# A change to a kernel

A Trainium2 kernel in raw Bass. Each change is traced through the code before it is run; then its result is given, and at the end why.

## The inputs

From the reference program:

~~~python
kernel_name = 'mk_gnn_ffn_d2_gnn_r8_2027c5'
~~~

The reference program's inputs, by name, type and shape:

~~~text
x: float32 [1250, 512]
src: int32 [41250]
dst: int32 [41250]
L0_gnn_wc: float32 [512, 512]
L0_gnn_wn: float32 [512, 512]
L0_gnn_bias: float32 [512]
L0_ffn_ln_g: float32 [512]
L0_ffn_ln_b: float32 [512]
L0_ffn_Wq: float32 [512, 512]
L0_ffn_Wk: float32 [512, 512]
L0_ffn_Wv: float32 [512, 512]
L0_ffn_Wo: float32 [512, 512]
L0_ffn_qn_g: float32 [64]
L0_ffn_kn_g: float32 [64]
L0_ffn_gate_W: float32 [512, 8]
L0_ffn_gate_b: float32 [8]
L0_ffn_W1: float32 [8, 512, 256]
L0_ffn_b1: float32 [8, 256]
L0_ffn_W2: float32 [8, 256, 512]
L0_ffn_b2: float32 [8, 512]
L1_gnn_W_self: float32 [512, 512]
L1_gnn_W_neigh: float32 [512, 512]
L1_gnn_bias: float32 [512]
L1_gnn_gamma: float32 [512]
L1_gnn_beta: float32 [512]
L1_ffn_pos_w: float32 [512, 1, 3]
L1_ffn_pos_b: float32 [512]
L1_ffn_qkv_w: float32 [1536, 512]
L1_ffn_qkv_b: float32 [1536]
L1_ffn_wo_w: float32 [512, 512]
L1_ffn_wo_b: float32 [512]
~~~

## The kernel

This version passes the check below. Parts that the changes do not touch are left out, as marked.

~~~python
from contextlib import ExitStack
import concourse.bass as bass
from concourse import mybir
F32 = mybir.dt.float32
F16 = mybir.dt.float16
F32R = mybir.dt.float32r
I32 = mybir.dt.int32
ALU = mybir.AluOpType
ACT = mybir.ActivationFunctionType
AX_X = mybir.AxisListType.X
P = 128
N = 1250
NT = (N + P - 1) // P
NP = NT * P
TAIL = N - (NT - 1) * P
D = 512
KD = D // P
H = 8
DH = D // H
# ... lines 20 to 44 left out
class Stage:
# ... lines 46 to 48 left out
    def signals(self, names):
        return [self.ctx.enter_context(self.nc.semaphore(f"{self.name}_{n}")) for n in names.split()]
# ... lines 51 to 54 left out
def load_consts(nc, m, io):
    with ExitStack() as ctx:
        s = Stage(nc, m, ctx, "ld")
        (s_zeroed, s_nodes, s_made, s_small) = s.signals(
# ... lines 59 to 71 left out
        def _(act):
            for vec, name in ((m.bias0, "L0_gnn_bias"), (m.bias1, "L1_gnn_bias"), (m.gamma1, "L1_gnn_gamma"),
                              (m.beta1, "L1_gnn_beta"), (m.wo_b, "L1_ffn_wo_b")):
                act.dma_start(vec[:, :], io[name].rearrange("(a d) -> a d", a=1).broadcast_to([P, D])
                              ).then_inc(s_small, 16)
            act.dma_start(m.v_b[:, :], io["L1_ffn_qkv_b"][2 * D:3 * D].rearrange("(a d) -> a d", a=1)
                          .broadcast_to([P, D])).then_inc(s_small, 16)
# ... lines 79 to 106 left out
def norm_scales(nc, m, twice=False):
    with ExitStack() as ctx:
        s = Stage(nc, m, ctx, "ns")
        (s_step, s_root) = s.signals(
# ... lines 111 to 121 left out
        def _(dve):
# ... lines 123 to 128 left out
            if twice:
                dve.tensor_tensor(tmp[:, 1, :], m.mv[:, :, 1], m.scale[:, :], ALU.mult).then_inc(s_step, 1)
                dve.wait_ge(s_step, n + 1)
                dve.tensor_tensor(tmp[:, 1, :], tmp[:, 1, :], m.scale[:, :], ALU.mult).then_inc(s_step, 1)
# ... lines 133 to 135 left out
                dve.tensor_tensor(m.scale[:, :], m.scale[:, :], tmp[:, 2, :], ALU.mult).then_inc(s_step, 1)
                n += 4
                dve.wait_ge(s_step, n)
            dve.scalar_tensor_tensor(out=m.shift[:, :], in0=m.mv[:, :, 0], scalar=-1.0, in1=m.scale[:, :],
                                     op0=ALU.mult, op1=ALU.mult)
def window(t):
    return min(max((t * SLOPE >> 6) - REACH, 0), N - WIN)
def count_edges(nc, m, io, ahead):
# ... lines 144 to 155 left out
    with ExitStack() as ctx:
        s = Stage(nc, m, ctx, "ce")
        (s_blank, s_edges, s_tiles, s_base, s_split, s_flag, s_turned, s_cols, s_lined, s_flagged, s_onehot, s_used,
         s_closed, s_drained, s_flipped, s_kept, s_shift) = s.signals(
            "blank edges tiles base split flag turned cols lined flagged onehot used closed drained flipped kept "
# ... lines 161 to 199 left out
        def _(dve):
# ... lines 201 to 204 left out
            dve.tensor_scalar(tile_i[:, :], tile_i[:, :], SLOPE, None, ALU.mult).then_inc(s_base, 1)
# ... lines 206 to 219 left out
            dve.scalar_tensor_tensor(out=key[:, 1, :, :], in0=key[:, 3, :, :], scalar=float(NT), in1=part[:, 1, :, :],
                                     op0=ALU.mult, op1=ALU.add).then_inc(s_split, 1)
            dve.scalar_tensor_tensor(out=key[:, 2, :, :], in0=raw[:, 1, :, :], scalar=float(NT), in1=part[:, 1, :, :],
                                     op0=ALU.mult, op1=ALU.add).then_inc(s_split, 1)
# ... lines 224 to 235 left out
            dve.wait_ge(s_turned, 1)
# ... lines 237 to 239 left out
            def one_hot(u, b_of, m_of, width):
                dve.tensor_scalar(hot_b[:, u, :], m.ruler[:, 0:P], b_of, None, ALU.is_equal)
                dve.tensor_scalar(hot_m[:, u, 0:width], m.ruler[:, 0:width], m_of, None, ALU.is_equal
# ... lines 243 to 258 left out
        def _(pe):
# ... lines 260 to 275 left out
            mm.then_inc(s_turned, 1)
# ... lines 277 to 330 left out
def node_rows(nc, m, xn, hi, lo):
    with ExitStack() as ctx:
        s = Stage(nc, m, ctx, "nr")
        (s_rows, s_high) = s.signals(
# ... lines 335 to 351 left out
def aggregate(nc, m, hi, lo, adj, agg, sums=None, spill=None):
    with ExitStack() as ctx:
        s = Stage(nc, m, ctx, "ag")
        (s_summed, s_kept_v, s_kept_a, s_spilled) = s.signals(
            "summed kept_v kept_a spilled")
# ... lines 357 to 364 left out
        def _(pe):
            with pe.Fori(0, NCH) as c:
                for f in range(KD):
                    pe.wait_ge(s_kept_a if f % 2 else s_kept_v, 2 * c + 1)
# ... lines 369 to 386 left out
        def _(act):
            for opened in (s_kept_a,):
                act.sem_inc(opened, 1)
            with act.Fori(0, NCH) as c:
                for f in (1, 3):
                    act.wait_ge(s_summed, KD * c + f + 1)
                    act.copy(agg[:, f, bass.ts(c, CH)], ps[:, f, 0:CH]).then_inc(s_kept_a, 1)
def graph_rows(nc, m, xn, agg, w_own, w_near, deg, bias, affine=None):
    with ExitStack() as ctx:
        s = Stage(nc, m, ctx, "gr")
        (s_inv, s_rows_in, s_near_in, s_cols, s_own_done, s_near_done, s_step, s_free_ps, s_free_t,
         s_root, s_passed) = s.signals(
            "inv rows_in near_in cols own_done near_done step free_ps free_t root passed")
        xs = s.sb("xs", [P, 2, D])
        near = s.sb("near", [P, 2, KD, P])
        xt = s.sb("xt", [P, 2, KD, P])
        hsum = s.sb("hsum", [P, 2, D])
# ... lines 404 to 406 left out
        inv = s.sb("inv", [P, NT])
# ... lines 408 to 452 left out
        def _(dve):
            for opened in (s_cols, s_free_ps):
                dve.sem_inc(opened, 1)
            dve.tensor_tensor(inv[:, :], deg[:, :], m.padded[:, :], ALU.add).then_inc(s_inv, 1)
            n = 1
            if affine:
                dve.wait_ge(s_inv, 1)
                dve.tensor_scalar(inv[:, :], inv[:, :], 1.0, None, ALU.max).then_inc(s_inv, 1)
                n = 2
            dve.wait_ge(s_inv, n)
            dve.reciprocal(inv[:, :], inv[:, :]).then_inc(s_inv, 1)
            dve.wait_ge(s_inv, n + 1)
            c = 9 if affine else 3
            with dve.Fori(0, NT // 2) as i:
                for u in range(2):
                    t = 2 * i + u
                    hs, x_t = hsum[:, u, :], m.X[:, bass.ds(t, 1), :]
                    dve.wait_ge(s_free_t, t + 2)
                    dve.wait_ge(s_own_done, 2 * i + 1)
                    dve.tensor_copy(xt[:, u, :, :], ps_t[:, u, :, :]).then_inc(s_cols, 1)
                    dve.wait_ge(s_near_done, t + 2)
                    dve.scalar_tensor_tensor(out=hs, in0=ps_n[:, u, :], scalar=inv[:, bass.ds(t, 1)],
                                             in1=bias[:, :], op0=ALU.mult, op1=ALU.add).then_inc(s_step, 1)
                    dve.wait_ge(s_own_done, t + 2)
                    dve.wait_ge(s_step, c * t + 1)
                    dve.tensor_tensor(hs, hs, ps_o[:, u, :], ALU.add).then_inc(s_step, 1)
                    dve.wait_ge(s_step, c * t + 2)
                    if affine:
                        dve.bn_stats(st[:, u, :], hs).then_inc(s_step, 1)
                        dve.wait_ge(s_step, c * t + 3)
                        dve.sem_inc(s_passed, 1)
                        dve.bn_aggr(mv[:, u, :], st[:, u, :]).then_inc(s_step, 1)
                        dve.wait_ge(s_root, t + 1)
                        dve.reciprocal(sc[:, u, 1:2], sc[:, u, 0:1]).then_inc(s_step, 1)
                        dve.wait_ge(s_step, c * t + 5)
                        dve.tensor_scalar(hs, hs, mv[:, u, 0:1], sc[:, u, 1:2],
                                          ALU.subtract, ALU.mult).then_inc(s_step, 1)
                        dve.wait_ge(s_step, c * t + 6)
                        dve.tensor_tensor(hs, hs, affine[0][:, :], ALU.mult).then_inc(s_step, 1)
                        dve.wait_ge(s_step, c * t + 7)
                        dve.tensor_tensor(hs, hs, affine[1][:, :], ALU.add).then_inc(s_step, 1)
                        dve.wait_ge(s_step, c * t + 8)
                    dve.tensor_tensor(x_t, x_t, hsum[:, u:u + 1, :], ALU.add).then_inc(s_step, 1)
                    dve.wait_ge(s_step, c * t + c)
                    dve.bn_stats(m.stats[:, bass.ds(t, 1), :], x_t).then_inc(s_free_ps, 1)
def turn_weights(nc, m, raws, outs):
    with ExitStack() as ctx:
        s = Stage(nc, m, ctx, "tw")
        (s_turned, s_kept) = s.signals(
            "turned kept")
        ps = s.psum("ps", [P, 2, KD, P])
        block = ctx.enter_context(nc.Block())
        work = [(raw, out, b) for raw, out in zip(raws, outs) for b in range(raw.shape[1])]
        @block.tensor
        def _(pe):
            for n, (raw, out, b) in enumerate(work):
                if n >= 2:
                    pe.wait_ge(s_kept, n - 1)
                for k in range(KD):
                    mm = pe.transpose(ps[:, n % 2, k, :], raw[:, b, k * P:(k + 1) * P], m.identf[:, :])
                mm.then_inc(s_turned, 1)
        @block.vector
        def _(dve):
            for n, (raw, out, b) in enumerate(work):
                dve.wait_ge(s_turned, n + 1)
                dve.tensor_copy(out[:, :, b * P:(b + 1) * P], ps[:, n % 2, :, :]).then_inc(s_kept, 1)
SEQ = [9, 0, 8, 1, 7, 2, 6, 3, 5, 4]
MATES = [(0, 2), (1, 3), (4, 6), (5, 7), (8, 9)]
LAG = 3
VLAG = 5
def causal_layer(nc, m, io, space, wqkv, gains, QO, KT, V, ahead):
    TN = H * NT
    HTS = VLAG + 2
    def width(t):
        return min((t + 1) * P, N)
    groups, before = [], [0]
    for n in range(TN):
        groups.append(pieces(width(SEQ[n % NT])))
        before.append(before[-1] + len(groups[-1]))
    kept_by, kept_upto = [], {"act": [], "dve": []}
    for n in range(TN):
        for g in range(len(groups[n])):
            who = "dve" if (g == 1 and SEQ[n % NT] >= 6) else "act"
            kept_by.append(who)
            for k in kept_upto:
                kept_upto[k].append((kept_upto[k][-1] if kept_upto[k] else 0) + (k == who))
    pairs = [(h * NT + a, h * NT + b) for h in range(H) for a, b in MATES]
    pair_of = {b: v for v, (a, b) in enumerate(pairs)}
    with ExitStack() as ctx:
        s = Stage(nc, m, ctx, "ca")
        (s_rows, s_turned_x, s_cols, s_gained, s_q_ps, s_k_ps, s_v_ps, s_sq, s_summed, s_root, s_inv, s_qn,
         s_qk_turned, s_qk_kept, s_v_kept, s_fetched_0, s_fetched_1, s_staged, s_staged_k, s_scored, s_masked,
         s_maxed, s_exp, s_inverse, s_probs, s_turned, s_kept_a, s_kept_d, s_weighed, s_o_a, s_o_d) = s.signals(
            "rows turned_x cols gained q_ps k_ps v_ps sq summed root inv qn qk_turned qk_kept v_kept fetched_0 "
            "fetched_1 staged staged_k scored masked maxed exp inverse probs turned kept_a kept_d weighed o_a o_d")
# ... lines 548 to 554 stand in the diff
        qs = space("qs", 92160, [P, 2, NP], F32R)
        kh = space("kh", 102400, [P, 2, NP], F32R)
        kl = space("kl", 112640, [P, 2, NP], F32R)
        qh = space("qh", 122880, [P, NP], F32R)
        ss = space("ss", 146816, [P, 3, 2, H])
        negm = space("negm", 147072, [P, TN])
        rsum = space("rsum", 147392, [P, TN])
        inv = space("inv", 147712, [P, TN])
        banks = s.psum("banks", [P, 8, BANK])
        block = ctx.enter_context(nc.Block())
        def ps_qk(t, n):
            return banks[:, 2 * (t % 2) + n, :]
        ps_x = banks[:, 4, :].rearrange("p (k c) -> p k c", k=KD)
        ps_v = banks[:, 7, :]
        def ps_r(n):
            return banks[:, 5 + n, :].rearrange("p (k c) -> p k c", k=KD)
        def logits(n):
            return (banks[:, 3:5, :] if n % 2 else banks[:, 0:3, :]).rearrange("p b c -> p (b c)")
        def ps_t(q):
            return banks[:, 5 + q % 2, :]
        ps_o = banks[:, 7, 0:P]
        def exps(n):
            return ex[n % 2][:, (n // 2) % 2, :]
        def turned(n):
            return pt[n % 2][:, (n // 2) % 2, :]
        @block.sync
        def _(sp):
            sp.wait_ge(s_qk_kept, 2 * NT)
            for h in range(H):
                i, half = h // 2, h % 2
                r = slice(half * DH, (half + 1) * DH)
                if h >= 2:
                    sp.wait_ge(s_scored, (h - 1) * NT)
                for arrived, rows in ((kl, KT), (qs, QO)):
                    for to in range(2):
                        sp.dma_start(arrived[to * DH:(to + 1) * DH, half:half + 1, :].bitcast(F32),
                                     rows[r, i:i + 1, :]).then_inc(s_fetched[half], 16)
                if h == 1:
                    sp.wait_ge(s_v_ps, NT)
                    for dst, src in ahead[1]:
                        sp.dma_start(dst, src).then_inc(ahead[0], 16)
            for half in range(2):
                sp.wait_ge(s_fetched[half], 64 * HP)
            sp.wait_ge(ahead[0], 16 * len(ahead[1]))
        @block.gpsimd
        def _(pool):
            upper, lower = slice(0, DH), slice(DH, P)
            def stage(h, step):
                half = h % 2
                if step == (2 if h == 0 else 0):
                    pool.wait_ge(s_fetched[half], 64 * (h // 2) + 64)
                if step == 0:
                    op = pool.tensor_copy(kh[:, half, :], kl[:, half, :].bitcast(F32))
                elif step == 1:
                    op = pool.tensor_tensor(kl[:, half, :], kl[:, half, :].bitcast(F32),
                                            kh[:, half, :].bitcast(F32), ALU.subtract)
                elif step == 2:
                    op = pool.tensor_copy(qh[lower, :], qs[lower, half, :].bitcast(F32))
                elif step == 3:
                    op = pool.tensor_tensor(qs[lower, half, :], qs[lower, half, :].bitcast(F32),
                                            qh[lower, :].bitcast(F32), ALU.subtract)
                else:
                    op = pool.tensor_copy(qs[upper, half, :], qs[upper, half, :].bitcast(F32))
                op.then_inc(s_staged, 1)
                pool.wait_ge(s_staged, 5 * h + step - 1)
            def normalise(n):
                w = width(SEQ[n % NT])
                pool.wait_ge(s_inverse, n + 1)
                pool.tensor_scalar(exps(n)[:, 0:w], exps(n)[:, 0:w], inv[:, n:n + 1], None, ALU.mult
                                   ).then_inc(s_probs, 1)
                pool.wait_ge(s_probs, n + 1)
            for step in (2, 3, 4):
                stage(0, step)
            for n in range(TN):
                normalise(n)
                h, idx = n // NT + 1, n % NT
                if h < H and 1 <= idx < 6:
                    stage(h, idx - 1)
        @block.tensor
        def _(pe):
            def turn_x(t):
                pe.wait_ge(s_rows, t + 1)
                if t:
                    pe.wait_ge(s_cols, t)
                for k in range(KD):
                    mm = pe.transpose(ps_x[:, k, :], hn[:, t % 2, k * P:(k + 1) * P], m.identf[:, :])
                mm.then_inc(s_turned_x, 1)
            def project(t, n, done):
                pe.wait_ge(s_cols, t + 1)
                if t >= 2:
                    pe.wait_ge(s_qn, 2 * (t - 2) + n + 1)
                for k in range(KD):
                    mm = pe.matmul(ps_qk(t, n), ht[:, t % HTS, k, :], wqkv[:, n, k, :],
                                   start=(k == 0), stop=(k == KD - 1))
                mm.then_inc(done, 1)
            def values(t):
                if t:
                    pe.wait_ge(s_v_kept, t)
                for k in range(KD):
                    mm = pe.matmul(ps_v, ht[:, t % HTS, k, :], wqkv[:, 2, k, :], start=(k == 0), stop=(k == KD - 1))
                mm.then_inc(s_v_ps, 1)
            def turn_qk(t):
                for n in range(2):
                    pe.wait_ge(s_qn, 2 * t + n + 1)
                    if t:
                        pe.wait_ge(s_qk_kept, 2 * (t - 1) + n + 1)
                    for k in range(KD):
                        mm = pe.transpose(ps_r(n)[:, k, :], qn[:, n, k * P:(k + 1) * P], m.identf[:, :])
                    mm.then_inc(s_qk_turned, 1)
            turn_x(0)
            for t in range(NT):
                project(t, 0, s_q_ps)
                if t:
                    turn_qk(t - 1)
                project(t, 1, s_k_ps)
                if t + 1 < NT:
                    turn_x(t + 1)
                if t >= VLAG:
                    values(t - VLAG)
            values(NT - VLAG)
            turn_qk(NT - 1)
            for t in range(NT - VLAG + 1, NT):
                values(t)
            def scores(n):
                h, idx = n // NT, n % NT
                half, t = h % 2, SEQ[idx]
                w_all = width(t)
                if h == 0:
                    pe.wait_ge(s_staged_k, 2)
                pe.wait_ge(s_staged, 5 * h + 3)
                if n >= 2:
                    pe.wait_ge(s_exp, n - 1)
                for part in (kh, kl):
                    for a, w in pieces(w_all):
                        mm = pe.matmul(logits(n)[:, a:a + w], qs[:, half, t * P:(t + 1) * P],
                                       part[:, half, a:a + w], start=(part is kh), stop=(part is kl))
                mm.then_inc(s_scored, 1)
            def turn(n):
                pe.wait_ge(s_probs, n + 1)
                for g, (a, w) in enumerate(groups[n]):
                    q = before[n] + g
                    if q < 2:
                        pe.wait_ge(s_qk_kept, 2 * NT)
                    else:
                        pe.wait_ge(s_kept_a if kept_by[q - 2] == "act" else s_kept_d,
                                   kept_upto[kept_by[q - 2]][q - 2])
                    for c in range(0, w, P):
                        b = min(P, w - c)
                        mm = pe.transpose(ps_t(q)[0:b, c:c + P], exps(n)[:, a + c:a + c + b], m.identf[:, :])
                    mm.then_inc(s_turned, 1)
            def weigh(v):
                h = pairs[v][0] // NT
                if v == 0:
                    pe.wait_ge(s_v_kept, NT)
                else:
                    pe.wait_ge(s_o_a, v)
                    pe.wait_ge(s_o_d, v)
                last = before[pairs[v][1] + 1] - 1
                pe.wait_ge(s_kept_a, kept_upto["act"][last])
                if kept_upto["dve"][last]:
                    pe.wait_ge(s_kept_d, kept_upto["dve"][last])
                ts = [SEQ[n % NT] for n in pairs[v]]
                for k in range(max(ts) + 1):
                    rows = min(P, N - k * P)
                    for c, (n, t) in enumerate(zip(pairs[v], ts)):
                        if k <= t:
                            mm = pe.matmul(ps_o[c * DH:(c + 1) * DH, :], V[0:rows, k, h * DH:(h + 1) * DH],
                                           turned(n)[0:rows, k * P:(k + 1) * P], start=(k == 0), stop=(k == t))
                mm.then_inc(s_weighed, 1)
            pe.wait_ge(s_qn, 2 * NT)
            for n in range(TN + LAG + 1):
                if n < TN:
                    scores(n)
                if n - LAG - 1 in pair_of:
                    weigh(pair_of[n - LAG - 1])
                if 0 <= n - LAG < TN:
                    turn(n - LAG)
        @block.scalar
        def _(act):
            def normed(t):
                if t >= 2:
                    act.wait_ge(s_turned_x, t - 1)
                act.activation(hn[:, t % 2, :], m.X[:, t, :], ACT.Identity, bias=m.shift[:, t:t + 1],
                               scale=m.scale[:, t:t + 1]).then_inc(s_rows, 1)
            def squares(t, n):
                act.wait_ge(s_k_ps if n else s_q_ps, t + 1)
                if t:
                    act.wait_ge(s_summed, 2 * (t - 1) + n + 1)
                act.activation(sq[:, n, :], ps_qk(t, n), ACT.Square).then_inc(s_sq, 1)
            def keep_qk(t, n):
                act.wait_ge(s_qk_turned, 2 * t + n + 1)
                act.activation((KT if n else QO)[:, :, t * P:(t + 1) * P], ps_r(n), ACT.Copy,
                               scale=gains[:, 2 * KD + n:2 * KD + n + 1]).then_inc(s_qk_kept, 1)
            def root(t):
                act.wait_ge(s_summed, 2 * t + 2)
                if t:
                    act.wait_ge(s_inv, t)
                act.activation(ss[:, 1, :, :], ss[:, 0, :, :], ACT.Sqrt, bias=m.eps[:, 1:2]).then_inc(s_root, 1)
            def keep_v(t):
                act.wait_ge(s_v_ps, t + 1)
                act.copy(V[:, t, :], ps_v).then_inc(s_v_kept, 1)
            act.wait_ge(s_gained, 1)
            normed(0)
            normed(1)
            for t in range(NT):
                squares(t, 0)
                if t:
                    keep_qk(t - 1, 0)
                    keep_qk(t - 1, 1)
                squares(t, 1)
                if t + 2 < NT:
                    normed(t + 2)
                root(t)
                if t >= VLAG:
                    keep_v(t - VLAG)
            keep_v(NT - VLAG)
            for n in range(2):
                keep_qk(NT - 1, n)
            for t in range(NT - VLAG + 1, NT):
                keep_v(t)
            def exponentials(n):
                w = width(SEQ[n % NT])
                act.wait_ge(s_maxed, n + 1)
                if n >= 4:
                    act.wait_ge(s_turned, before[n - 3])
                act.activation(exps(n)[:, 0:w], logits(n)[:, 0:w], ACT.Exp, bias=negm[:, n:n + 1],
                               accum_out=rsum[:, n:n + 1]).then_inc(s_exp, 1)
            def keep(n):
                for g, (a, w) in enumerate(groups[n]):
                    q = before[n] + g
                    if kept_by[q] == "act":
                        act.wait_ge(s_turned, q + 1)
                        w = -(-w // P) * P
                        act.copy(turned(n)[:, a:a + w], ps_t(q)[:, 0:w]).then_inc(s_kept_a, 1)
            def keep_o(v):
                n = pairs[v][0]
                h, t = n // NT, SEQ[n % NT]
                act.wait_ge(s_weighed, v + 1)
                act.copy(QO[(h % 2) * DH:(h % 2 + 1) * DH, h // 2, t * P:(t + 1) * P], ps_o[0:DH, :]
                         ).then_inc(s_o_a, 1)
            for n in range(TN + LAG + 1):
                if 0 <= n - 1 < TN:
                    exponentials(n - 1)
                if n - LAG - 1 in pair_of:
                    keep_o(pair_of[n - LAG - 1])
                if 0 <= n - LAG < TN:
                    keep(n - LAG)
        @block.vector
        def _(dve):
            def scale_cols(t):
                dve.wait_ge(s_turned_x, t + 1)
                if t >= HTS:
                    dve.wait_ge(s_v_ps, t - HTS + 1)
                for k in range(KD):
                    ins = dve.tensor_scalar(ht[:, t % HTS, k, :], ps_x[:, k, :], gains[:, k:k + 1],
                                            gains[:, KD + k:KD + k + 1], ALU.mult, ALU.add)
                ins.then_inc(s_cols, 1)
            def sums(t, n):
                dve.wait_ge(s_sq, 2 * t + n + 1)
                if t and n == 0:
                    dve.wait_ge(s_root, t)
                dve.tensor_reduce(ss[:, 0, n, :], sq[:, n, :].rearrange("p (h d) -> p h d", h=H), AX_X, ALU.add
                                  ).then_inc(s_summed, 1)
            def unit(t):
                dve.wait_ge(s_root, t + 1)
                dve.reciprocal(ss[:, 2, :, :], ss[:, 1, :, :]).then_inc(s_inv, 1)
                dve.wait_ge(s_inv, t + 1)
                for n in range(2):
                    if t:
                        dve.wait_ge(s_qk_turned, 2 * (t - 1) + n + 1)
                    dve.tensor_tensor(qn[:, n, :].rearrange("p (h d) -> p h d", h=H),
                                      ps_qk(t, n).rearrange("p (h d) -> p h d", h=H),
                                      ss[:, 2, n, :].unsqueeze(2).broadcast_to([P, H, DH]), ALU.mult
                                      ).then_inc(s_qn, 1)
            dve.tensor_scalar(gains[:, 2 * KD + 1:2 * KD + 2], gains[:, 2 * KD + 1:2 * KD + 2], float(DH) ** 0.5,
                              None, ALU.mult).then_inc(s_gained, 1)
            scale_cols(0)
            for t in range(NT):
                sums(t, 0)
                sums(t, 1)
                if t + 1 < NT:
                    scale_cols(t + 1)
                unit(t)
            dve.wait_ge(s_fetched[0], 64)
            dve.tensor_copy(kh[:, 0, :], kl[:, 0, :].bitcast(F32)).then_inc(s_staged_k, 1)
            dve.wait_ge(s_staged_k, 1)
            dve.tensor_tensor(kl[:, 0, :], kl[:, 0, :].bitcast(F32), kh[:, 0, :].bitcast(F32), ALU.subtract
                              ).then_inc(s_staged_k, 1)
            def largest(n):
                t = SEQ[n % NT]
                w = width(t)
                own = logits(n)[:, t * P:w]
                dve.wait_ge(s_scored, n + 1)
                dve.tensor_tensor(own, own, m.causal[:, 0:w - t * P], ALU.add).then_inc(s_masked, 1)
                dve.wait_ge(s_masked, n + 1)
                dve.tensor_reduce(negm[:, n:n + 1], logits(n)[:, 0:w], AX_X, ALU.max, negate=True
                                  ).then_inc(s_maxed, 1)
            def invert(n):
                dve.wait_ge(s_exp, n + 1)
                dve.reciprocal(inv[:, n:n + 1], rsum[:, n:n + 1]).then_inc(s_inverse, 1)
            def keep(n):
                for g, (a, w) in enumerate(groups[n]):
                    q = before[n] + g
                    if kept_by[q] == "dve":
                        dve.wait_ge(s_turned, q + 1)
                        dve.tensor_copy(turned(n)[:, a:a + w], ps_t(q)[:, 0:w]).then_inc(s_kept_d, 1)
            def keep_o(v):
                n = pairs[v][1]
                h, t = n // NT, SEQ[n % NT]
                dve.wait_ge(s_weighed, v + 1)
                dve.tensor_copy(QO[(h % 2) * DH:(h % 2 + 1) * DH, h // 2, t * P:(t + 1) * P], ps_o[DH:P, :]
                                ).then_inc(s_o_d, 1)
            for n in range(TN + LAG + 1):
                if n < TN:
                    largest(n)
                if 0 <= n - 1 < TN:
                    invert(n - 1)
                if n - LAG - 1 in pair_of:
                    keep_o(pair_of[n - LAG - 1])
                if 0 <= n - LAG < TN:
                    keep(n - LAG)
def experts(nc, m, io, space, QO, wo, gw, gb, b1, b2, s_early, early_done, w1, w2, AT, at_kept):
    GROUPS = pieces(N)
    NG = len(GROUPS)
    HB, XB, HIDS = 4, 3, 3
    def tiles(G):
        a, w = GROUPS[G]
        return range(a // P, (a + w + P - 1) // P)
    def rows(t):
        return P if t < NT - 1 else TAIL
    h_use, x_use = {}, {}
    for G in range(NG):
        if G == 0:
            for f in range(KD):
                h_use["own", 0, f] = len(h_use)
        for e in range(EX):
            for j in range(2):
                h_use["w1", G, e, j] = len(h_use)
            if G + 1 < NG:
                if 2 <= e < 2 + KD:
                    h_use["own", G + 1, e - 2] = len(h_use)
    for G in range(NG):
        for t in tiles(G):
            x_use["b2", t] = len(x_use)
        for e in range(EX):
            for t in tiles(G):
                x_use[e, t] = len(x_use)
    with ExitStack() as ctx:
        s = Stage(nc, m, ctx, "ex")
        (s_at, s_w2, s_h_ps, s_h_free, s_logits, s_shifted, s_expd, s_step, s_gate, s_gate_t, s_gate_row,
         s_x_ps, s_x_free, s_w2_read) = s.signals(
            "at w2 h_ps h_free logits shifted expd step gate gate_t gate_row x_ps x_free w2_read")
        yt = space("yt", 61440, [P, 2, KD, BANK])
        hid = space("hid", 77824, [P, HIDS, 2, BANK])
        g = space("g", 146816, [P, NT, EX])
        gx = space("gx", 147136, [P, 2, 4, EX])
        gs = space("gs", 147392, [P, 3, NT])
        gt = space("gt", 147520, [EX, BANK])
        ps_h = s.psum("ps_h", [P, HB, BANK])
        ps_x = s.psum("ps_x", [P, XB, BANK])
        ps_g = s.psum("ps_g", [P, BANK])
        block = ctx.enter_context(nc.Block())
        def h_bank(u):
            return ps_h[:, u % HB, :]
        def x_bank(v):
            return ps_x[:, v % XB, :]
        @block.sync
        def _(sp):
            w2_rows = io["L0_ffn_W2"].rearrange("e (b p) n -> p (e b) n", p=P)
            for a in range(0, FB, FB // 4):
                sp.dma_start(w2[:, a:a + FB // 4, :], w2_rows[:, a:a + FB // 4, :]).then_inc(s_w2, 16)
            sp.dma_start(AT[:, :, :].rearrange("p a d -> p (a d)"), at_kept[:, :]).then_inc(s_at, 16)
            sp.wait_ge(s_at, 16)
        @block.tensor
        def _(pe):
            def open_h(u):
                if u >= HB:
                    pe.wait_ge(s_h_free, u - HB + 1)
            def open_x(v):
                if v >= XB:
                    pe.wait_ge(s_x_free, v - XB + 1)
            def own(G, f):
                u = h_use["own", G, f]
                a, w = GROUPS[G]
                open_h(u)
                for k in range(KD):
                    mm = pe.matmul(h_bank(u)[:, 0:w], wo[:, k, f * P:(f + 1) * P], QO[:, k, a:a + w],
                                   start=(k == 0), stop=(k == KD - 1))
                mm.then_inc(s_h_ps, 1)
            def logits(G):
                pe.wait_ge(s_h_free, h_use["own", G, KD - 1] + 1)
                if G:
                    pe.wait_ge(s_gate_row, G)
                for r, t in enumerate(tiles(G)):
                    to = ps_g[0:rows(t), r * EX:(r + 1) * EX]
                    for k in range(KD):
                        pe.matmul(to, yt[:, G % 2, k, r * P:r * P + rows(t)], gw[:, k, :], start=(k == 0), stop=False)
                    mm = pe.matmul(to, m.ones[0:1, 0:rows(t)], gb[:, :], start=False, stop=True)
                mm.then_inc(s_logits, 1)
            def w1_of(G, e):
# ... lines 955 to 1047 left out
        def _(dve):
            def gates(G):
# ... lines 1050 to 1053 left out
                most, total, inv = (gs[:, n, t0:t0 + nr] for n in range(3))
# ... lines 1055 to 1062 left out
                dve.reciprocal(inv, total).then_inc(s_step, 1)
                dve.wait_ge(s_step, 3 * G + 3)
                dve.tensor_tensor(g[:, t0:t0 + nr, :], gx[:, 1, 0:nr, :], inv.unsqueeze(2).broadcast_to([P, nr, EX]),
                                  ALU.mult).then_inc(s_gate, 1)
# ... lines 1067 to 1072 left out
            def add(G, e):
                for t in tiles(G):
# ... lines 1075 to 1080 left out
                    else:
                        dve.wait_ge(s_x_free, v - len(tiles(G)) + 1)
                        dve.scalar_tensor_tensor(out=x_t, in0=x_bank(v)[0:n, :], scalar=g[0:n, t, e:e + 1], in1=x_t,
                                                 op0=ALU.mult, op1=ALU.add).then_inc(s_x_free, 1)
# ... lines 1085 to 1096 left out
def conv_cols(nc, m, io, ct):
    with ExitStack() as ctx:
        s = Stage(nc, m, ctx, "cv")
        (s_small, s_rows, s_turned, s_cols, s_edge, s_mid, s_step) = s.signals(
            "small rows turned cols edge mid step")
        z = s.sb("z", [P, KD, NP + 2])
        zn = s.sb("zn", [P, 2, D])
# ... lines 1104 to 1114 left out
        def _(pe):
            for opened in (s_turned,):
                pe.sem_inc(opened, 1)
            with pe.Fori(0, NT // 2) as i:
                for u in range(2):
# ... lines 1120 to 1123 left out
                    mm.then_inc(s_turned, 1)
        @block.scalar
        def _(act):
            with act.Fori(0, NT // 2) as i:
                for u in range(2):
                    t = 2 * i + u
                    act.wait_ge(s_turned, 2 * i + 1)
# ... lines 1131 to 1139 left out
        def _(dve):
            for opened in (s_cols,):
                dve.sem_inc(opened, 1)
            with dve.Fori(0, NT // 2) as i:
                for u in range(2):
                    t = 2 * i + u
                    dve.wait_ge(s_turned, t + 2)
# ... lines 1147 to 1152 left out
            for k in range(KD):
                dve.wait_ge(s_mid, k + 1)
                for n, tap in enumerate((0, 2)):
                    dve.scalar_tensor_tensor(out=ct[:, k, :], in0=z[:, k, tap:tap + NP], scalar=taps[:, k, tap:tap + 1],
                                             in1=ct[:, k, :], op0=ALU.mult, op1=ALU.add).then_inc(s_step, 1)
                    dve.wait_ge(s_step, 3 * k + n + 1)
                dve.tensor_tensor(ct[:, k, :], ct[:, k, :], z[:, k, 1:NP + 1], ALU.add).then_inc(s_step, 1)
def top_qkv(nc, m, io, ct, wt, QO, KT, V):
    with ExitStack() as ctx:
        s = Stage(nc, m, ctx, "tq")
        (s_small, s_projected, s_kept, s_cut, s_v_ps, s_v_kept) = s.signals(
# ... lines 1164 to 1169 left out
        scale = float(D) ** -0.5
        @block.sync
        def _(sp):
            sp.dma_start(qb[:, :], io["L1_ffn_qkv_b"][0:2 * D].rearrange("(k p) -> p k", p=P)).then_inc(s_small, 16)
            sp.wait_ge(s_small, 16)
        @block.tensor
        def _(pe):
# ... lines 1177 to 1185 left out
            with pe.Fori(0, NT // 2) as i:
                for u in range(2):
# ... lines 1188 to 1190 left out
                    for k in range(KD):
                        mm = pe.matmul(ps_v[:, u, :], cs[:, u, k, :], wt[:, k, 2 * D:3 * D],
# ... lines 1193 to 1202 left out
        def _(dve):
# ... lines 1204 to 1206 left out
            with dve.Fori(0, NCH) as c:
                for f in range(2 * KD):
                    dve.wait_ge(s_projected, 2 * KD * c + f + 1)
                    out = (QO if f < KD else KT)[:, f % KD, bass.ts(c, CH)]
                    dve.tensor_scalar(out, ps[:, f % 4, 0:CH], qb[:, f:f + 1], scale if f < KD else 1.0,
                                      ALU.add, ALU.mult).then_inc(s_kept, 1)
# ... lines 1213 to 1218 left out
def top_attention(nc, m, QO, KT, V, wo, out):
    TN = H * NT
# ... lines 1221 to 1224 left out
    with ExitStack() as ctx:
        s = Stage(nc, m, ctx, "ta")
        (s_fetched_0, s_fetched_1, s_staged, s_scored, s_max, s_negm, s_read, s_max2, s_topped, s_exp, s_rest,
         s_sum, s_inv, s_blank, s_probs, s_turned, s_kept, s_weighed, s_drained, s_normed, s_biased,
         s_projected, s_final, s_stored) = s.signals(
            "fetched_0 fetched_1 staged scored max negm read max2 topped exp rest sum inv blank probs turned kept "
            "weighed drained normed biased projected final stored")
# ... lines 1232 to 1244 left out
        inv = s.sb("inv", [P, TN])
# ... lines 1246 to 1274 left out
        def _(pool):
# ... lines 1276 to 1295 left out
            def negate(n):
                pool.wait_ge(s_max, n + 1)
                pool.tensor_scalar(negm[:, n:n + 1], m8[:, n % TOPS, 0:1], -1.0, None, ALU.mult).then_inc(s_negm, 1)
                pool.wait_ge(s_negm, n + 1)
            def subtract(n):
                pool.wait_ge(s_exp, n + 1)
                pool.wait_ge(s_rest, n + 1)
                pool.tensor_tensor(ex[:, n % EXS, 0:N], ex[:, n % EXS, 0:N], left[:, n % LEFT, :], ALU.subtract
                                   ).then_inc(s_probs, 1)
                pool.wait_ge(s_probs, n + 1)
            def normalise(n):
                i, half, t = place(n)
                r = slice(half * DH, (half + 1) * DH)
                pool.wait_ge(s_drained, n + 1)
                pool.wait_ge(s_kept, NG * min(n + 2, TN) + (1 if n + 2 > TN else 0))
                pool.tensor_tensor(QO[r, i, t * P:(t + 1) * P], ot[r, n % 2, :], pt[r, (n + 1) % 2, RC:RC + P],
                                   ALU.mult).then_inc(s_normed, 1)
                pool.wait_ge(s_normed, n + 1)
# ... lines 1314 to 1317 left out
            for n in range(TN + 4):
# ... lines 1319 to 1322 left out
                if 0 <= n - 4 < TN:
                    normalise(n - 4)
# ... lines 1325 to 1331 left out
        def _(pe):
            def scores(n):
                i, half, t = place(n)
                pe.wait_ge(s_staged, 5 * (n // NT) + 5)
                if n >= 2:
                    pe.wait_ge(s_exp, n - 1)
# ... lines 1338 to 1343 left out
            def spread(n):
                pe.wait_ge(s_inv, n // 2 + 1)
                return pe.matmul(ps_t[:, 2 * P:3 * P], inv[:, n:n + 1].broadcast_to([P, P]), m.identf[:, :],
                                 start=True, stop=True)
            def turn(n, g):
                if g == 0:
                    pe.wait_ge(s_probs, n + 1)
# ... lines 1351 to 1358 left out
                mm.then_inc(s_turned, 1)
            def weigh(n, g):
# ... lines 1361 to 1368 left out
                if g == NG - 1:
                    mm.then_inc(s_weighed, 1)
            def project(t):
                pe.wait_ge(s_normed, TN - NT + t + 1)
                b = (t // 3) % 2
                pe.wait_ge(s_exp, TN - 1 + b)
# ... lines 1375 to 1401 left out
            spread(TN - 1).then_inc(s_turned, 1)
# ... lines 1403 to 1405 left out
        def _(act):
            def exponentials(n):
                act.wait_ge(s_read, n + 1)
                act.wait_ge(s_negm, n + 1)
                if n >= EXS:
                    act.wait_ge(s_turned, NG * (n - EXS + 1))
                act.activation(ex[:, n % EXS, 0:N], logits(n)[:, 0:N], ACT.Exp, bias=negm[:, n:n + 1]
                               ).then_inc(s_exp, 1)
# ... lines 1414 to 1421 left out
            def keep(n, g):
                act.wait_ge(s_turned, NG * n + g + 1)
                if g == 0 and n >= 2:
                    act.wait_ge(s_weighed, n - 1)
# ... lines 1426 to 1431 left out
            def drain(n):
                i, half, t = place(n)
                r = slice(half * DH, (half + 1) * DH)
                act.wait_ge(s_weighed, n + 1)
# ... lines 1436 to 1453 left out
            act.wait_ge(s_turned, NG * TN + 1)
# ... lines 1455 to 1457 left out
        def _(dve):
            def largest(n):
# ... lines 1460 to 1465 left out
                if n >= LEFT:
                    dve.wait_ge(s_probs, n - LEFT + 1)
# ... lines 1468 to 1472 left out
            def invert(j):
                dve.wait_ge(s_sum, 2 * j + 2)
                dve.reciprocal(inv[:, 2 * j:2 * j + 2], rsum[:, 2 * j:2 * j + 2]).then_inc(s_inv, 1)
# ... lines 1476 to 1496 left out
class Memory:
    def __init__(self, nc, ctx):
# ... lines 1499 to 1501 left out
        self.X = sb("X", [P, NT, D])
# ... lines 1503 to 1515 left out
        self.bias0, self.bias1, self.gamma1, self.beta1, self.wo_b, self.v_b = (
            sb(name, [P, D]) for name in ("bias0", "bias1", "gamma1", "beta1", "wo_b", "v_b"))
def build(nc, io, out):
    with ExitStack() as whole, nc.allow_non_contiguous_dma(reason="vectors of a few hundred elements"):
        m = Memory(nc, whole)
        floor = TOP - nc.sbuf_bytes_remaining
        def space(name, at, shape, dt=F32):
            return nc.alloc_sbuf_tensor_at(name, shape, dt, offset=floor + at)
        at_kept = nc.dram_tensor("at_kept", (P, NT * NP), F16).ap()
        wqkv = space("wqkv", 150400, [P, 3, KD, D])
        gains = space("gains", 148096, [P, 2 * KD + 2])
        load_consts(nc, m, io)
        with ExitStack() as ctx:
            m.AT = ctx.enter_context(nc.sbuf_tensor("AT", [P, NT, NP], F16))
            m.A = ctx.enter_context(nc.sbuf_tensor("A", [P, NT, NP], F16))
            wc = ctx.enter_context(nc.sbuf_tensor("wc", [P, KD, D], F32))
            wn = ctx.enter_context(nc.sbuf_tensor("wn", [P, KD, D], F32))
# ... lines 1533 to 1542 left out
        QO = space("QO", 0, [P, KD, NP])
        KT = space("KT", 20480, [P, KD, NP])
        V = space("V", 40960, [P, NT, D])
        wo = space("wo0", 128000, [P, KD, D])
        gw = space("gw", 136192, [P, KD, EX])
        gb = space("gb", 136320, [1, EX])
        b1 = space("b1", 136352, [P, FB])
        b2 = space("b2", 136416, [EX, D])
        w1 = [space(f"w1_{e}", 150400 + 4096 * e if e < 6 else 138624 + 4096 * (e - 6), [P, KD, FF]) for e in range(EX)]
        w2 = space("w2", 20480, [P, FB, D])
        AT = space("AT1", 102400, [P, NT, NP], F16)
        with ExitStack() as ctx:
# ... lines 1555 to 1562 left out
            causal_layer(nc, m, io, space, wqkv, gains, QO, KT, V, (w1_in, early))
            experts(nc, m, io, space, QO, wo, gw, gb, b1, b2, w1_in, 16 * len(early), w1, w2, AT, at_kept)
        m.AT = AT
        with ExitStack() as ctx:
            raw = ctx.enter_context(nc.sbuf_tensor("raw_g", [P, 2, KD, D], F32))
            ws = ctx.enter_context(nc.sbuf_tensor("ws", [P, KD, D], F32))
            wn = ctx.enter_context(nc.sbuf_tensor("wn1", [P, KD, D], F32))
# ... lines 1570 to 1573 left out
        with ExitStack() as ctx:
            QO = ctx.enter_context(nc.sbuf_tensor("QO1", [P, KD, NP], F32))
            KT = ctx.enter_context(nc.sbuf_tensor("KT1", [P, KD, NP], F32))
            V = ctx.enter_context(nc.sbuf_tensor("V1", [P, NT, D], F32))
            wo = ctx.enter_context(nc.sbuf_tensor("wo1", [P, KD, D], F32))
            norm_scales(nc, m)
            with ExitStack() as pre:
                wt = pre.enter_context(nc.sbuf_tensor("wt", [P, KD, 3 * D], F32))
                with ExitStack() as r:
                    raw = r.enter_context(nc.sbuf_tensor("raw_q", [P, 4 * KD, D], F32))
# ... lines 1584 to 1590 left out
def graph_layer(nc, m, adj, deg, w_own, w_near, bias, affine=None, sums=None, spill=None):
    with ExitStack() as ctx:
        s = Stage(nc, m, ctx, "gl")
        xn = s.sb("xn", [P, NT, D])
        agg = s.sb("agg", [P, KD, NP])
        norm_scales(nc, m)
        with ExitStack() as parts:
            p = Stage(nc, m, parts, "gp")
            hi = p.sb("hi", [P, NT, D], F16)
            lo = p.sb("lo", [P, NT, D], F16)
# ... lines 1601 to 1608 left out
def kernel(**inputs):
# ... lines 1610 to 1618 left out
    out = nc.dram_tensor("out_x", (N, D), F32, kind="ExternalOutput").ap()
# ... lines 1620 to 1622 left out
~~~

## The check

Each version is built for the chip and then run in the instruction-level simulator with its race detector on. The run must end, and the outputs must be finite and agree with the reference within bounds. A version can fail by a data race, a semaphore race, a deadlock, NaN or inf, wrong values, a read of memory that it has not written, or a refusal by the build. The simulator fills memory that was never written with NaN and refuses most reads of bytes that still belong to an earlier tile.

## Change 1, to the kernel above

~~~diff
--- before.py
+++ after.py
@@ -548,7 +548,7 @@
         s_fetched = (s_fetched_0, s_fetched_1)
         hn = space("hn", 61440, [P, 2, D])
         ht = space("ht", 61440 + 4096, [P, HTS, KD, P])
-        sq = space("sq", 61440 + 18432, [P, 2, D])
+        sq = space("sq", 61440 + 4096, [P, 2, D])
         qn = space("qn", 61440 + 22528, [P, 2, D])
         ex = [space("ex_big", 61440, [P, 2, NP]), space("ex_small", 61440 + 10240, [P, 2, NP // 2])]
         pt = [space("pt_big", 61440 + 15360, [P, 2, NP]), space("pt_small", 61440 + 25600, [P, 2, NP // 2])]
~~~

### Trace

1. The diff has one hunk. `sq` keeps shape [P, 2, D] in F32, but its offset goes from 61440 + 18432 to 61440 + 4096. Touched: the SBUF bytes of `sq`, whatever else sits there, and the semaphores around its writer and reader (`s_sq`, `s_summed`, `s_q_ps`, `s_k_ps`). No PSUM bank, shape or index changes.

2. Byte map per partition, relative to `floor`. `hn` is 2*512*4 = 4096 bytes, at 61440..65536. `ht` is [P, HTS, KD, P] with `HTS = VLAG + 2` = 7, so 7*4*128*4 = 14336 bytes, at 65536..79872. The old `sq` took 79872..83968, directly between `ht` and `qn` (83968..88064). The new `sq` takes 65536..69632. Each `ht` slot is 2048 bytes, so `sq[:, 0, :]` is exactly `ht` slot 0 and `sq[:, 1, :]` is exactly `ht` slot 1.

3. Would the build refuse the overlap? `space` calls `nc.alloc_sbuf_tensor_at` at a fixed offset. The unchanged lines already place `ex_big` at 61440 over `hn` and `ht`, and `pt_big` over later bytes, so aliasing by address is accepted. The new end lies far below the old one, so no space limit is met, and the operands keep their dtype and alignment. This route gives no failure.

4. Who uses `ht` slot 0? The writer is `scale_cols(0)` on VectorE, four `tensor_scalar` instructions, the last raising `s_cols`. The readers on TensorE are `project(0, 0, s_q_ps)`, `project(0, 1, s_k_ps)` and `values(0)`. The last is issued in the loop trip t = 5, as `if t >= VLAG: values(t - VLAG)`.

5. Who writes `sq` slot 0? `squares(0, 0)` on ScalarE: `act.wait_ge(s_k_ps if n else s_q_ps, t + 1)`, here `s_q_ps` >= 1, then `act.activation(sq[:, n, :], ps_qk(t, n), ACT.Square)`. With t = 0 the `s_summed` wait is skipped. The wait is met when the fourth matmul of `project(0, 0)` completes.

6. Is that write ordered against the reads of `project(0, 1)`? On TensorE at t = 0 the order is `turn_x(0)`, `project(0, 0)`, then at once `project(0, 1)`, because `if t: turn_qk(t - 1)` is skipped. `project(0, 1)` waits only for `s_cols` >= 1, already met; its `s_qn` wait needs t >= 2. Nothing on TensorE waits for `s_sq` or for anything following from it. ScalarE does not wait for `s_k_ps` before `squares(0, 0)` either. So the ScalarE write to 65536..67584 and the four matmuls reading `ht[:, 0, k, :]` in those bytes have no edge in either direction. The engines are independent and meet only through semaphores, as the Trainium skill's architecture page says. In time they also overlap: the matmuls of K run just as the square of Q starts.

7. Slot 1, first trip: `squares(0, 1)` waits `s_k_ps` >= 1 and writes slot 1. `scale_cols(1)` writes the same bytes on VectorE, after `sums(0, 1)`, which waits `s_sq` >= 2. That pair is ordered. The reader `project(1, 0)` waits `s_cols` >= 2. At t = 1, `squares(1, 1)` waits `s_k_ps` >= 2, so both projections of tile 1 are over. Between ScalarE and TensorE this slot has no race there.

8. Middle trip: `values(0)` at t = 5 needs the normalised columns of tile 0. By then `squares(0, 0)`, `squares(1, 0)` and later ones have written squares of Q over slot 0, and `scale_cols(7)` restores the slot only for tile 7. So V of tile 0 would be built from squares, and V of tile 1 likewise. `squares(5, 0)` waits `s_q_ps` >= 6, met before `values(0)` reads, so another unordered pair stands there.

9. Last trips: `ht` slot 0 holds tile 7, written by `scale_cols(7)` in the trip t = 6 after `s_v_ps` >= 1. `squares(7, 0)` waits `s_q_ps` >= 8, and `project(7, 1)` again reads slot 0 with no wait on the square. The same race appears, and `values(7)` reads spoiled bytes.

10. Deadlock: no wait or increment moved, and all counts stay as they were. NaN: the squares are finite and the bytes are written, so NaN is not the first sign.

11. Weighing: the unordered write of `squares(0, 0)` against the reads of `project(0, 1)` exists on every schedule and comes in the first trip of the layer. Wrong V values follow only from trip 5 on and show only in the output comparison. The forecast is a data race on the bytes shared by `sq` and `ht`, with wrong values behind it.

Verdict before the run: it fails with a data race (chance of passing: 2 in 100).

### Result

The version read memory that it had not written, or went out of bounds.

~~~text
RuntimeError: Attempt to read data for sbuf tensor ht_3460 (id: 78) accessed memory that's potentially conflicting with
  - sq_3461 (line 1523, 
~~~

## Why change 1 failed

Another version passed the same check. Against the failing version (the hunks that bear on the fault; 4 others are left out):

~~~diff
--- before.py
+++ after.py
@@ -542,13 +542,14 @@
         s = Stage(nc, m, ctx, "ca")
         (s_rows, s_turned_x, s_cols, s_gained, s_q_ps, s_k_ps, s_v_ps, s_sq, s_summed, s_root, s_inv, s_qn,
          s_qk_turned, s_qk_kept, s_v_kept, s_fetched_0, s_fetched_1, s_staged, s_staged_k, s_scored, s_masked,
-         s_maxed, s_exp, s_inverse, s_probs, s_turned, s_kept_a, s_kept_d, s_weighed, s_o_a, s_o_d) = s.signals(
+         s_maxed, s_exp, s_inverse, s_probs_d, s_probs_p, s_turned, s_kept_a, s_kept_d, s_weighed, s_o_a,
+         s_o_d) = s.signals(
             "rows turned_x cols gained q_ps k_ps v_ps sq summed root inv qn qk_turned qk_kept v_kept fetched_0 "
-            "fetched_1 staged staged_k scored masked maxed exp inverse probs turned kept_a kept_d weighed o_a o_d")
+            "fetched_1 staged staged_k scored masked maxed exp inverse probs_d probs_p turned kept_a kept_d weighed o_a o_d")
         s_fetched = (s_fetched_0, s_fetched_1)
         hn = space("hn", 61440, [P, 2, D])
         ht = space("ht", 61440 + 4096, [P, HTS, KD, P])
-        sq = space("sq", 61440 + 4096, [P, 2, D])
+        sq = space("sq", 61440 + 18432, [P, 2, D])
         qn = space("qn", 61440 + 22528, [P, 2, D])
         ex = [space("ex_big", 61440, [P, 2, NP]), space("ex_small", 61440 + 10240, [P, 2, NP // 2])]
         pt = [space("pt_big", 61440 + 15360, [P, 2, NP]), space("pt_small", 61440 + 25600, [P, 2, NP // 2])]
~~~

The changed line `sq = space("sq", 61440 + 4096, [P, 2, D])` puts 4096 bytes at 65536..69632, which are slots 0 and 1 of `ht` (2048 bytes each). `scale_cols(0)` fills slot 0; `squares(0, 0)` then writes squares of Q there, while `ht` still has readers: `project(0, 1)` and, in trip 5, `values(0)`. The message says that a read of `ht` met bytes conflicting with `sq`. The deciding rule comes from the stated check and the message: most reads through one tensor of bytes that another tensor has since claimed are refused.

The message does not name the reading instruction. It may be `project(0, 1)`, if the square landed first. The read in `values(0)` too is placed after a square by semaphores: `project(3, 0)` waits for `s_qn` >= 3, and `unit(1)` depends on `s_sq` >= 4, so `squares(1, 0)` has overwritten slot 0 by then.

Restoring `61440 + 18432` puts `sq` at 79872..83968, between `ht` and `qn`, and cures the overlap. The other printed edit, which splits `s_probs` into two signals, does not touch these bytes; four further hunks are not printed. A chip would be harmed too (not run): the code itself makes V of tile 0 from squares instead of normalised columns.

The trace in hindsight. The overlap and its victims were found, but the kind of failure was not. Step 10 tested only for deadlock and NaN and closed with "the squares are finite and the bytes are written". It never asked whether a read through `ht` is allowed over bytes last written through `sq`, though the check says most such reads are refused. Step 3 accepted aliasing because `ex_big` already lies over `hn` and `ht`. What protects that case is lifetime: `ex_big` is used only after the last `values` call, when `ht` has no reader left, whereas `sq` and `ht` alternate inside the loop.

Step 11 then ranked the race of `squares(0, 0)` against `project(0, 1)` first and said wrong values "show only in the output comparison". The read in `values(0)`, already followed in step 8, is a certain refusal even with every access ordered, so a refused read should have been weighed against a data race. The unordered pair itself is real; the run just did not report it. Step 6 is too broad where it says that nothing on TensorE waits for anything following from `s_sq`: the `s_qn` waits in `turn_qk` and in `project` from tile 2 on do follow from it. Its claim holds up to `project(0, 1)`, and those later waits too place `values(0)` after the squares. The byte map and the wait counts recount correctly.

To carry over. When a buffer at a fixed address is moved over another, compare their lifetimes: if the old tensor is read after the new one is written, the simulator may refuse that read as a conflict before any race or wrong value is reported.
